# Gated graph-convolution layer with edge messages, batch normalisation and scatter-add

A Trainium2 kernel in raw Bass, and a series of changes to it. Each change is traced through the code, then its result is given.

Edges are handled `G` columns at a time over `TURNS` turns, with `run_turns` peeling the first `RING` turns, looping the middle and unrolling the rest. Sync loads node and edge slots, gpsimd gathers the two end rows of each edge, the tensor engine transposes, centres and multiplies them in PSUM, the scalar engine evaluates squares, `Ln` and `Exp`, and the vector engine does the reductions and elementwise steps. A first pass writes the pre-activations into `pre` and collects batch-norm statistics while the node rows are normalised and stored to `out`. A second pass applies the affine, gate and softplus, sums runs of equal destinations and scatter-adds them into `out`. Each engine has its own stream in the block, and every order between engines comes from a semaphore wait; inside the turns most counts are derived from the turn index.

## The inputs

The reference program's inputs, by name, type and shape:

~~~text
x: float32 [100000, 64]
src: int32 [25000]
dst: int32 [25000]
edge_attr_64: float32 [25000, 64]
L0_gnn_W_filter: float32 [64, 192]
L0_gnn_b_filter: float32 [64]
L0_gnn_gamma_filter: float32 [64]
L0_gnn_beta_filter: float32 [64]
L0_gnn_W_core: float32 [64, 192]
L0_gnn_b_core: float32 [64]
L0_gnn_gamma_core: float32 [64]
L0_gnn_beta_core: float32 [64]
~~~

## The kernel

This version passes the check below.

~~~python
from contextlib import ExitStack
import concourse.bass as bass
from concourse import mybir
F32 = mybir.dt.float32
I32 = mybir.dt.int32
ALU = mybir.AluOpType
ACT = mybir.ActivationFunctionType
AX_X = mybir.AxisListType.X
P = 128
RING = 4
BIG = float(1 << 20)
LN_EPS = 1e-5
BN_EPS = 1e-5
class Turn:
    def __init__(self, eng, i, j, shift=0, known=None):
        self.eng, self.i, self.j, self.shift, self.known = eng, i, j, shift, {} if known is None else known
        if isinstance(i, int):
            self.i, self.shift = i + shift, 0
    def back(self, n):
        at = self.j - n
        return Turn(self.eng, self.i, at % RING, self.shift + at // RING, self.known)
    def within(self, turns):
        return not isinstance(self.i, int) or 0 <= RING * self.i + self.j < turns
    def exists(self):
        return not isinstance(self.i, int) or self.i >= 0
    def is_number(self, k):
        return isinstance(self.i, int) and RING * self.i + self.j == k
    def linear(self, scale, add):
        if isinstance(self.i, int):
            return scale * self.i + add
        if (scale, add) not in self.known:
            self.known[scale, add] = self.eng.snap(self.i * scale + add)
        return self.known[scale, add]
    def count(self, unit):
        return self.linear(unit, unit * (self.shift + 1))
    def count_all(self, unit, short=0):
        return self.linear(unit * RING, unit * (RING * self.shift + self.j + 1) - short)
    def at(self, step):
        return self.linear(step * RING, step * (RING * self.shift + self.j))
def wait_turn(eng, semaphore, turn, unit=1, short=0):
    if turn.exists():
        eng.wait_ge(semaphore, turn.count_all(unit, short))
def wait_slot(eng, semaphores, turn, count):
    if turn.exists():
        eng.wait_ge(semaphores[turn.j], turn.count(16 * count))
def run_turns(eng, body, looped, turns):
    for j in range(RING):
        body(Turn(eng, 0, j))
    with eng.Fori(1, looped // RING) as i:
        known = {}
        for j in range(RING):
            body(Turn(eng, i, j, known=known))
    for k in range(looped // RING * RING, turns):
        body(Turn(eng, k // RING, k % RING))
def gnn_layer(nc, x, src, dst, edge_attr, w_filter, b_filter, g_filter, be_filter,
              w_core, b_core, g_core, be_core, out):
    N, D = x.shape
    E = edge_attr.shape[0]
    G = 4
    C = 2 * D
    EDGE_COLS = -(-E // P)
    TURNS = EDGE_COLS // G
    DUP = P * EDGE_COLS - E
    NODE_ROWS = N // P
    REST = N - P * NODE_ROWS
    R = -(-NODE_ROWS // (TURNS - 3))
    NODE_TURNS = -(-NODE_ROWS // R)
    R_LAST = NODE_ROWS - R * (NODE_TURNS - 1)
    assert D == 64 and C == P and EDGE_COLS % G == 0 and TURNS % RING == 1 and DUP < EDGE_COLS
    assert 0 < REST <= P
    PA = (P - 1) // 16 * 16
    CHUNKS = TURNS + 1
    x_rows = x[0:P * NODE_ROWS, :].rearrange("(p r) d -> p r d", p=P)
    out_rows = out[0:P * NODE_ROWS, :].rearrange("(p r) d -> p r d", p=P)
    edge_rows = edge_attr[0:(P - 1) * EDGE_COLS, :].rearrange("(p t) d -> p t d", p=P - 1)
    edge_last = edge_attr[E - EDGE_COLS:E, :].rearrange("(p t) d -> p t d", p=1)
    ctx = ExitStack()
    with ctx:
        def sb(name, shape, dt=F32):
            return ctx.enter_context(nc.sbuf_tensor(name, shape, dt))
        def sem(name):
            return ctx.enter_context(nc.semaphore(name))
        def sems(name):
            return [sem(f"{name}{j}") for j in range(RING)]
        ident = sb("ident", [P, P])
        lower = sb("lower", [P, P])
        ones = sb("ones", [P, P])
        w_cat = sb("w_cat", [P, 2 * D])
        w_edge = sb("w_edge", [P, D])
        wt_nodes = sb("wt_nodes", [P, C])
        wt_edge = sb("wt_edge", [D, C])
        bias = sb("bias", [P, 1])
        gamma = sb("gamma", [P, 1])
        beta = sb("beta", [P, 1])
        ln_eps = sb("ln_eps", [P, 1])
        idx = sb("idx", [P, 2, EDGE_COLS + RING * G], I32)
        gather_idx = sb("gather_idx", [P, RING, 2, G], I32)
        dst_once = sb("dst_once", [P, EDGE_COLS], I32)
        dst_next = sb("dst_next", [P, EDGE_COLS], I32)
        same = sb("same", [P, EDGE_COLS])
        falls = sb("falls", [P, EDGE_COLS])
        dst_f = sb("dst_f", [P, EDGE_COLS])
        goes_now = sb("goes_now", [P, RING, G])
        run_idx = sb("run_idx", [P, EDGE_COLS], I32)
        goes_on = sb("goes_on", [P, EDGE_COLS])
        nfalls = sb("nfalls", [P, 1])
        is_sorted = sb("is_sorted", [P, 1])
        unsorted = sb("unsorted", [P, 1], I32)
        pre = sb("pre", [P, TURNS * G * P])
        nodes = sb("nodes", [P, RING, R, D])
        node_y = sb("node_y", [P, RING, R, D])
        node_sq = sb("node_sq", [P, R, D])
        node_sum = sb("node_sum", [P, 2, R])
        node_var = sb("node_var", [P, 2, R])
        node_ln = sb("node_ln", [P, R])
        node_v = sb("node_v", [P, 2, R])
        node_root = sb("node_root", [P, 2, R])
        newton = sb("newton", [P, 2, R])
        node_rstd = sb("node_rstd", [P, R])
        ends = sb("ends", [P, RING, G, 2, D])
        edge = sb("edge", [P, RING, G, D])
        mean_of = sb("mean_of", [P, P])
        centre_of = sb("centre_of", [P, P])
        ends_t = sb("ends_t", [P, 2, G * P])
        edge_t = sb("edge_t", [D, RING, G * P])
        ends_sq = sb("ends_sq", [P, G * P])
        ends_ln = sb("ends_ln", [P, G * P])
        ends_rstd = sb("ends_rstd", [P, 2, G * P])
        ends_h = sb("ends_h", [P, 2, G * P])
        stats = sb("stats", [P, CHUNKS, 6])
        rest = sb("rest", [P, 6, D])
        rest_c = sb("rest_c", [P, 8])
        moments = sb("moments", [P, 2])
        bn = sb("bn", [P, 8])
        bn_root, root_gamma, neg_mean, bn_scale, bn_shift = (bn[:, k:k + 1] for k in (1, 4, 5, 6, 7))
        an = ends_t
        logs = ends_rstd[:].rearrange("p b (t c) -> p b t c", t=G)
        exps = ends_sq[:].rearrange("p (t c) -> p t c", t=G)
        spare = ends_h[:].rearrange("p b (t n d) -> p n b t d", t=G, n=2)
        gate = spare[:, 0]
        c_abs = spare[:, 1, 0]
        signal = sb("signal", [P, G, D])
        msg = sb("msg", [P, G, D])
        run = sb("run", [P, RING, G, D])
        scatter_idx = sb("scatter_idx", [P, RING, G], I32)
        key = sb("key", [P, 1])
        keys = sb("keys", [P, P])
        equal = sb("equal", [P, P])
        earlier = sb("earlier", [P, P])
        repeats = sb("repeats", [P, 2])
        once_idx = sb("once_idx", [P, 1], I32)
        part = sb("part", [P, D])
        total = sb("total", [P, D])
        def banks(name, shape):
            return [ctx.enter_context(nc.psum_tensor(f"{name}{b}", shape, F32)) for b in range(2)]
        turned_ps = banks("turned_ps", [P, G * P])
        centred_ps = banks("centred_ps", [P, G * P])
        pre_ps = banks("pre_ps", [P, G * P])
        edge_ps = ctx.enter_context(nc.psum_tensor("edge_ps", [P, G * P], F32))
        var_ps = ctx.enter_context(nc.psum_tensor("var_ps", [P, G * P], F32))
        w_ps, k_ps = centred_ps
        idx_loaded = sem("idx_loaded")
        const_loaded = sem("const_loaded")
        const_made = sem("const_made")
        act_waited = sem("act_waited")
        pe_waited = sem("pe_waited")
        waited = sem("waited")
        mean_cleared = sem("mean_cleared")
        pads_set = sem("pads_set")
        w_turned = sem("w_turned")
        w_ready = sem("w_ready")
        rest_loaded = sem("rest_loaded")
        rest_stored = sem("rest_stored")
        rest_var = sem("rest_var")
        rest_ready = sem("rest_ready")
        rest_ln = sem("rest_ln")
        rest_rstd = sem("rest_rstd")
        link = sem("link")
        bn_ready = sem("bn_ready")
        falls_ready = sem("falls_ready")
        falls_summed = sem("falls_summed")
        runs_ready = sem("runs_ready")
        idx_staged = sem("idx_staged")
        gathered = sems("gathered")
        nodes_loaded = sems("nodes_loaded")
        edges_loaded = sems("edges_loaded")
        node_summed = sem("node_summed")
        node_centred = sem("node_centred")
        node_squared = sem("node_squared")
        node_var_ready = sem("node_var_ready")
        node_ln_ready = sem("node_ln_ready")
        node_root_ready = sem("node_root_ready")
        newton_1 = sem("newton_1")
        newton_2 = sem("newton_2")
        node_rstd_ready = sem("node_rstd_ready")
        node_h_ready = sem("node_h_ready")
        y_ready = sem("y_ready")
        y_stored = sems("y_stored")
        centre_ready = sem("centre_ready")
        edge_turned = sem("edge_turned")
        turned = sem("turned")
        ends_copied = sem("ends_copied")
        edge_copied = sem("edge_copied")
        centred = sem("centred")
        squared = sem("squared")
        var_done = sem("var_done")
        ln_ready = sem("ln_ready")
        rstd_ready = sem("rstd_ready")
        h_ready = sem("h_ready")
        multiplied = sem("multiplied")
        pre_copied = sem("pre_copied")
        counted = sem("counted")
        bn_var = sem("bn_var")
        bn_ln = sem("bn_ln")
        bn_rstd = sem("bn_rstd")
        affine_done = sem("affine_done")
        act_turned = sem("act_turned")
        gate_exp = sem("gate_exp")
        abs_done = sem("abs_done")
        core_exp = sem("core_exp")
        log_done = sem("log_done")
        gate_ready = sem("gate_ready")
        signal_ready = sem("signal_ready")
        msg_ready = sem("msg_ready")
        run_step = sem("run_step")
        sidx_staged = sem("sidx_staged")
        goes_staged = sem("goes_staged")
        scattered = sems("scattered")
        run_kept = sem("run_kept")
        def combine_sems(name):
            return {s: sem(f"{name}_{s}") for s in
                    ("key", "keys", "turned", "equal", "earlier", "counted", "flagged", "idx", "part", "summed",
                     "total", "added")}
        tail = combine_sems("tail")
        each = combine_sems("each")
        block = ctx.enter_context(nc.Block())
        LOOPED = NODE_TURNS - 1
        LAST = TURNS - 1
        CONST_LOADED = 16 * (4 + 6 + 6)
        IDX_LOADED = 16 * 6
        CONST_MADE = 9
        @block.sync
        def _(sp):
            sp.wait_ge(pads_set, 3)
            for k, table in enumerate((dst, src)):
                rows = table[0:(P - 1) * EDGE_COLS].rearrange("(p t) -> p t", p=P - 1)
                sp.dma_start(idx[0:PA, k, 0:EDGE_COLS], rows[0:PA, :]).then_inc(idx_loaded, 16)
                sp.dma_start(idx[PA:P - 1, k, 0:EDGE_COLS], rows[PA:P - 1, :]).then_inc(idx_loaded, 16)
                sp.dma_start(idx[P - 1:P, k, 0:EDGE_COLS],
                             table[E - EDGE_COLS:E].rearrange("(p t) -> p t", p=1)).then_inc(idx_loaded, 16)
            def loads(t):
                if t.within(NODE_TURNS):
                    rows = R_LAST if t.is_number(NODE_TURNS - 1) else R
                    wait_turn(sp, y_ready, t.back(RING))
                    sp.dma_start(nodes[:, t.j, 0:rows, :], x_rows[:, bass.ds(t.at(R), rows), :]).then_inc(
                        nodes_loaded[t.j], 16)
                if t.within(TURNS):
                    wait_turn(sp, edge_turned, t.back(RING))
                    for d, s in ((edge[0:PA], edge_rows[0:PA]), (edge[PA:P - 1], edge_rows[PA:P - 1]),
                                 (edge[P - 1:P], edge_last)):
                        sp.dma_start(d[:, t.j, :, :], s[:, bass.ds(t.at(G), G), :]).then_inc(edges_loaded[t.j], 16)
            def store(t):
                if not t.within(NODE_TURNS):
                    return
                rows = R_LAST if t.is_number(NODE_TURNS - 1) else R
                wait_turn(sp, y_ready, t)
                sp.dma_start(out_rows[:, bass.ds(t.at(R), rows), :], node_y[:, t.j, 0:rows, :]).then_inc(
                    y_stored[t.j], 16)
            def turn(t):
                store(t.back(RING))
                loads(t)
                if t.is_number(1):
                    small_loads()
            def small_loads():
                sp.dma_start(rest[0:REST, 0, :], x[P * NODE_ROWS:N, :]).then_inc(rest_loaded, 16)
                for w, at in ((w_filter, 0), (w_core, D)):
                    sp.dma_start(w_cat[at:at + D, :], w[:, 0:2 * D]).then_inc(const_loaded, 16)
                    sp.dma_start(w_edge[at:at + D, :], w[:, 2 * D:3 * D]).then_inc(const_loaded, 16)
                for col, filt, core in ((bias, b_filter, b_core), (gamma, g_filter, g_core),
                                        (beta, be_filter, be_core)):
                    for v, at in ((filt, 0), (core, D)):
                        sp.dma_start(col[at:at + D, :], v.rearrange("(d o) -> d o", o=1)).then_inc(const_loaded, 16)
                rows = dst[0:(P - 1) * EDGE_COLS].rearrange("(p t) -> p t", p=P - 1)
                after = dst[1:(P - 1) * EDGE_COLS + 1].rearrange("(p t) -> p t", p=P - 1)
                for d, s in ((dst_once, rows), (dst_next, after)):
                    sp.dma_start(d[0:PA, :], s[0:PA, :]).then_inc(const_loaded, 16)
                    sp.dma_start(d[PA:P - 1, :], s[PA:P - 1, :]).then_inc(const_loaded, 16)
                sp.dma_start(dst_once[P - 1:P, DUP:EDGE_COLS],
                             dst[E - EDGE_COLS + DUP:E].rearrange("(p t) -> p t", p=1)).then_inc(const_loaded, 16)
                sp.dma_start(dst_next[P - 1:P, 0:EDGE_COLS - 1],
                             dst[E - EDGE_COLS + 1:E].rearrange("(p t) -> p t", p=1)).then_inc(const_loaded, 16)
            run_turns(sp, turn, LOOPED, TURNS + RING)
            sp.wait_ge(rest_ready, 1)
            sp.dma_start(out[P * NODE_ROWS:N, :], rest[0:REST, 5, :]).then_inc(rest_stored, 16)
        @block.gpsimd
        def _(pool):
            nc.gpsimd.memset(idx[:, :, EDGE_COLS:], 0).then_inc(pads_set, 1)
            nc.gpsimd.memset(dst_once[:], int(BIG)).then_inc(pads_set, 1)
            nc.gpsimd.memset(dst_next[:], int(BIG)).then_inc(pads_set, 1)
            nc.gpsimd.memset(ident[:], 0.0).then_inc(const_made, 1)
            nc.gpsimd.memset(ones[:], 1.0).then_inc(const_made, 1)
            nc.gpsimd.memset(ln_eps[:], LN_EPS).then_inc(const_made, 1)
            nc.gpsimd.memset(goes_on[:, 0:1], 0.0).then_inc(const_made, 1)
            nc.gpsimd.memset(run[:, RING - 1, G - 1, :], 0.0).then_inc(const_made, 1)
            nc.gpsimd.memset(mean_of[:], 0.0).then_inc(mean_cleared, 1)
            pool.wait_ge(mean_cleared, 1)
            for half in range(2):
                part_of = slice(half * D, (half + 1) * D)
                nc.gpsimd.memset(mean_of[part_of, part_of], 1.0 / D).then_inc(const_made, 1)
            pool.wait_ge(const_made, 7)
            nc.gpsimd.affine_select(out=ident[:], in_=ident[:], compare_op=ALU.not_equal, fill=1.0, base=0,
                                    pattern=[[-1, P]], channel_multiplier=1).then_inc(const_made, 1)
            nc.gpsimd.affine_select(out=lower[:], in_=ones[:], compare_op=ALU.is_gt, fill=0.0, base=0,
                                    pattern=[[-1, P]], channel_multiplier=1).then_inc(const_made, 1)
            def gathers(t):
                wait_turn(pool, turned, t.back(RING))
                wait_turn(pool, idx_staged, t)
                pool.sem_inc(waited, 1)
                for tile in range(G):
                    for side in range(2):
                        pool.indirect_dma_start(
                            out=ends[:, t.j, tile, side, :], out_offset=None, in_=x,
                            in_offset=bass.IndirectOffsetOnAxis(ap=gather_idx[:, t.j, side, tile:tile + 1], axis=0),
                        ).then_inc(gathered[t.j], 16)
            run_turns(pool, gathers, TURNS, TURNS)
            end = Turn(pool, TURNS // RING, 0)
            for n in range(RING):
                wait_slot(pool, y_stored, Turn(pool, 0, NODE_TURNS - 1).back(n), 1)
            pool.wait_ge(rest_stored, 16)
            last_row = pool.snap(pool.to_reg(N - 1))
            def add_rows(values, index):
                return pool.indirect_dma_start(
                    out=out, out_offset=bass.IndirectOffsetOnAxis(ap=index, axis=0), in_=values, in_offset=None,
                    bounds_check=last_row, oob_is_err=False, compute_op=ALU.add)
            def scatter(t):
                wait_turn(pool, sidx_staged, t)
                for tile in range(G):
                    if t.is_number(TURNS - 1) and tile == G - 1:
                        continue
                    wait_turn(pool, run_step, t, G, G - 1 - tile)
                    pool.sem_inc(waited, 1)
                    add_rows(run[:, t.j, tile, :], scatter_idx[:, t.j, tile:tile + 1]).then_inc(scattered[t.j], 16)
            run_turns(pool, scatter, TURNS, TURNS)
            for n in range(1, RING):
                wait_slot(pool, scattered, end.back(n), G)
            pool.wait_ge(scattered[end.j], end.count(16 * G) - 16)
            with pool.If(pool.value_load(unsorted[0:1, 0:1], min_val=0, max_val=E)):
                with pool.Fori(0, EDGE_COLS - 1) as t:
                    pool.wait_ge(each["total"], pool.snap(t + 1))
                    pool.wait_ge(each["idx"], pool.snap(t + 1))
                    pool.sem_inc(waited, 1)
                    add_rows(total[:], once_idx[:]).then_inc(each["added"], 16)
                    pool.wait_ge(each["added"], pool.snap(16 * t + 16))
            pool.wait_ge(tail["total"], 1)
            pool.wait_ge(tail["idx"], 1)
            add_rows(total[:], once_idx[:]).then_inc(tail["added"], 16)
            pool.wait_ge(tail["added"], 16)
        @block.scalar
        def _(act):
            def stage_idx(t):
                nc.scalar.copy(gather_idx[:, t.j, :, :], idx[:, :, bass.ds(t.at(G), G)]).then_inc(idx_staged, 1)
            nc.scalar.preload_act_table_set("natural_log_exp_and_others")
            act.wait_ge(idx_loaded, IDX_LOADED)
            act.wait_ge(pads_set, 3)
            for j in range(RING):
                stage_idx(Turn(act, 0, j))
            act.wait_ge(w_turned, 1)
            nc.scalar.copy(wt_nodes[:], w_ps[:, 0:C]).then_inc(w_ready, 1)
            nc.scalar.copy(wt_edge[:], w_ps[0:D, C:2 * C]).then_inc(w_ready, 1)
            act.wait_ge(rest_var, 1)
            act.wait_ge(const_made, CONST_MADE)
            nc.scalar.activation(rest_c[0:REST, 3:4], rest_c[0:REST, 2:3], ACT.Ln, bias=ln_eps[0:REST, :],
                                 scale=1.0 / D).then_inc(rest_ln, 1)
            act.wait_ge(rest_ln, 1)
            nc.scalar.activation(rest_c[0:REST, 4:5], rest_c[0:REST, 3:4], ACT.Exp, scale=-0.5).then_inc(rest_rstd, 1)
            def copy_turned(t):
                if not t.within(TURNS):
                    return
                wait_turn(act, multiplied, t.back(RING))
                wait_turn(act, edge_turned, t)
                nc.scalar.copy(edge_t[:, t.j, :], edge_ps[0:D, :]).then_inc(edge_copied, 1)
                wait_turn(act, centred, t.back(2))
                wait_turn(act, turned, t)
                nc.scalar.copy(ends_t[:, t.j % 2, :], turned_ps[t.j % 2][:]).then_inc(ends_copied, 1)
                if not t.is_number(TURNS - 1):
                    stage_idx(t.back(-RING))
            def root_ends(t):
                if not t.within(TURNS):
                    return
                wait_turn(act, h_ready, t.back(2))
                wait_turn(act, var_done, t)
                nc.scalar.activation(ends_ln[:], var_ps[:], ACT.Ln, bias=ln_eps[:], scale=1.0).then_inc(ln_ready, 1)
                wait_turn(act, ln_ready, t)
                nc.scalar.activation(ends_rstd[:, t.j % 2, :], ends_ln[:], ACT.Exp, scale=-0.5).then_inc(
                    rstd_ready, 1)
            def keep_pre(t):
                if not t.within(TURNS):
                    return
                wait_turn(act, multiplied, t)
                act.wait_ge(const_loaded, CONST_LOADED)
                nc.scalar.activation(pre[:, bass.ds(t.at(G * P), G * P)], pre_ps[t.j % 2][:], ACT.Identity,
                                     bias=bias[:], scale=1.0).then_inc(pre_copied, 1)
            def square_nodes(t):
                if not t.within(NODE_TURNS):
                    return
                wait_turn(act, node_var_ready, t.back(1))
                wait_turn(act, node_centred, t)
                nc.scalar.activation(node_sq[:], node_y[:, t.j], ACT.Square).then_inc(node_squared, 1)
            def square_ends(t):
                if not t.within(TURNS):
                    return
                wait_turn(act, var_done, t.back(1))
                wait_turn(act, centred, t)
                nc.scalar.activation(ends_sq[:], centred_ps[t.j % 2][:], ACT.Square).then_inc(squared, 1)
            def root_nodes(t):
                if not t.within(NODE_TURNS):
                    return
                b = t.j % 2
                wait_turn(act, node_h_ready, t.back(2))
                wait_turn(act, node_var_ready, t)
                nc.scalar.activation(node_ln[:], node_var[:, b, :], ACT.Ln, bias=ln_eps[:], scale=1.0 / D).then_inc(
                    node_ln_ready, 1)
                nc.scalar.activation(node_v[:, b, :], node_var[:, b, :], ACT.Identity, bias=ln_eps[:], scale=1.0 / D)
                wait_turn(act, node_ln_ready, t)
                nc.scalar.activation(node_root[:, b, :], node_ln[:], ACT.Exp, scale=-0.5).then_inc(
                    node_root_ready, 1)
            def turn(t):
                copy_turned(t)
                square_nodes(t)
                square_ends(t)
                keep_pre(t.back(1))
                root_nodes(t)
                root_ends(t)
            def last_turn(t):
                keep_pre(t.back(1))
                copy_turned(t)
                square_ends(t)
                root_ends(t)
                keep_pre(t)
            run_turns(act, turn, LOOPED, TURNS - 1)
            last_turn(Turn(act, LAST // RING, LAST % RING))
            end = Turn(act, TURNS // RING, 0)
            act.wait_ge(bn_var, 1)
            nc.scalar.activation(bn[:, 0:1], moments[:, 1:2], ACT.Ln, bias=ln_eps[:], scale=1.0).then_inc(bn_ln, 1)
            act.wait_ge(bn_ln, 1)
            nc.scalar.activation(bn_root, bn[:, 0:1], ACT.Exp, scale=-0.5).then_inc(bn_rstd, 1)
            def keep_runs(t):
                if not t.exists():
                    return
                wait_turn(act, run_step, t, G)
                act.sem_inc(act_waited, 1)
                nc.scalar.copy(pre[:, bass.ds(t.at(G * P), G * D)],
                               run[:, t.j, :, :].rearrange("p t d -> p (t d)")).then_inc(run_kept, 1)
            def affine(t):
                wait_turn(act, act_turned, t.back(2))
                nc.scalar.activation(an[:, t.j % 2, :], pre[:, bass.ds(t.at(G * P), G * P)], ACT.Identity,
                                     bias=bn_shift, scale=bn_scale).then_inc(affine_done, 1)
            def exponentials(t):
                b = t.j % 2
                edges = turned_ps[b][:].rearrange("p (t c) -> p t c", t=G)
                wait_turn(act, act_turned, t)
                nc.scalar.activation(c_abs, edges[:, :, D:C], ACT.Abs).then_inc(abs_done, 1)
                wait_turn(act, log_done, t.back(1))
                nc.scalar.activation(exps[:, :, 0:D], edges[:, :, 0:D], ACT.Exp).then_inc(gate_exp, 1)
                wait_turn(act, abs_done, t)
                nc.scalar.activation(exps[:, :, D:C], c_abs, ACT.Exp, scale=-1.0).then_inc(core_exp, 1)
                if not t.is_number(LAST):
                    affine(t.back(-1))
                wait_turn(act, gate_exp, t)
                wait_turn(act, core_exp, t)
                wait_turn(act, signal_ready, t.back(2))
                nc.scalar.activation(logs[:, b], exps[:], ACT.Ln, bias=ones[:, 0:1], scale=1.0).then_inc(log_done, 1)
                wait_turn(act, log_done, t)
                wait_turn(act, msg_ready, t.back(2))
                nc.scalar.activation(gate[:, b], logs[:, b, :, 0:D], ACT.Exp, scale=-1.0).then_inc(gate_ready, 1)
                keep_runs(t.back(1))
            act.wait_ge(bn_ready, 1)
            affine(Turn(act, 0, 0))
            run_turns(act, exponentials, TURNS, TURNS)
            keep_runs(end)
        @block.tensor
        def _(pe):
            def combine(s, n):
                pe.wait_ge(s["keys"], n)
                nc.tensor.transpose(k_ps[:, 0:P], keys[:], ident[:]).then_inc(s["turned"], 1)
                pe.wait_ge(s["equal"], n)
                pe.wait_ge(s["part"], n)
                nc.tensor.matmul(w_ps[:, 0:D], equal[:], part[:], start=True, stop=True).then_inc(s["summed"], 1)
            pe.wait_ge(const_made, CONST_MADE)
            pe.wait_ge(const_loaded, CONST_LOADED)
            nc.tensor.transpose(w_ps[:, 0:C], w_cat[:], ident[:])
            nc.tensor.transpose(w_ps[0:D, C:2 * C], w_edge[:], ident[:]).then_inc(w_turned, 1)
            pe.wait_ge(falls_ready, 1)
            nc.tensor.matmul(k_ps[:, 0:1], ones[:], nfalls[:], start=True, stop=True).then_inc(falls_summed, 1)
            pe.wait_ge(w_ready, 2)
            pe.wait_ge(centre_ready, 1)
            def turn_rows(t):
                if not t.within(TURNS):
                    return
                b = t.j % 2
                wait_turn(pe, edge_copied, t.back(1))
                wait_slot(pe, edges_loaded, t, 3)
                pe.sem_inc(pe_waited, 1)
                for tile in range(G):
                    last = nc.tensor.transpose(edge_ps[0:D, tile * P:(tile + 1) * P], edge[:, t.j, tile, :],
                                               ident[:])
                last.then_inc(edge_turned, 1)
                wait_turn(pe, ends_copied, t.back(2))
                wait_slot(pe, gathered, t, 2 * G)
                for tile in range(G):
                    last = nc.tensor.transpose(turned_ps[b][:, tile * P:(tile + 1) * P],
                                               ends[:, t.j, tile].rearrange("p s d -> p (s d)"), ident[:])
                last.then_inc(turned, 1)
            def centre(t):
                if not t.within(TURNS):
                    return
                wait_turn(pe, h_ready, t.back(2))
                wait_turn(pe, ends_copied, t)
                nc.tensor.matmul(centred_ps[t.j % 2][:], centre_of[:], ends_t[:, t.j % 2, :], start=True,
                                 stop=True).then_inc(centred, 1)
            def variance(t):
                if not t.within(TURNS):
                    return
                wait_turn(pe, ln_ready, t.back(1))
                wait_turn(pe, squared, t)
                nc.tensor.matmul(var_ps[:], mean_of[:], ends_sq[:], start=True, stop=True).then_inc(var_done, 1)
            def product(t):
                if not t.within(TURNS):
                    return
                b = t.j % 2
                wait_turn(pe, pre_copied, t.back(2))
                wait_turn(pe, edge_copied, t)
                nc.tensor.matmul(pre_ps[b][:], wt_edge[:], edge_t[:, t.j, :], start=True, stop=False)
                wait_turn(pe, h_ready, t)
                nc.tensor.matmul(pre_ps[b][:], wt_nodes[:], ends_h[:, b, :], start=False, stop=True).then_inc(
                    multiplied, 1)
            def turn(t):
                turn_rows(t)
                centre(t)
                product(t.back(1))
                variance(t)
            def last_turn(t):
                product(t.back(1))
                turn_rows(t)
                centre(t)
                variance(t)
                product(t)
            run_turns(pe, turn, LOOPED, TURNS - 1)
            last_turn(Turn(pe, LAST // RING, LAST % RING))
            def turn_activations(t):
                b = t.j % 2
                wait_turn(pe, signal_ready, t.back(2))
                wait_turn(pe, affine_done, t)
                pe.wait_ge(const_made, CONST_MADE)
                for tile in range(G):
                    at = slice(tile * P, (tile + 1) * P)
                    last = nc.tensor.transpose(turned_ps[b][:, at], an[:, b, at], ident[:])
                last.then_inc(act_turned, 1)
            run_turns(pe, turn_activations, TURNS, TURNS)
            pe.wait_ge(runs_ready, 1)
            with pe.If(pe.value_load(unsorted[0:1, 0:1], min_val=0, max_val=E)):
                with pe.Fori(0, EDGE_COLS - 1) as t:
                    combine(each, pe.snap(t + 1))
            combine(tail, 1)
        @block.vector
        def _(dve):
            links = [0]
            def linked(instruction):
                links[0] += 1
                instruction.then_inc(link, 1)
                dve.wait_ge(link, links[0])
            V = nc.vector
            def per_row(col):
                return col.unsqueeze(2).to_broadcast([P, R, D])
            dve.wait_ge(const_loaded, CONST_LOADED)
            dve.wait_ge(idx_loaded, IDX_LOADED)
            dve.wait_ge(const_made, CONST_MADE)
            V.tensor_tensor(centre_of[:], ident[:], mean_of[:], ALU.subtract).then_inc(centre_ready, 1)
            linked(V.tensor_tensor(falls[:], dst_next[:], idx[:, 0, 0:EDGE_COLS], ALU.is_lt))
            V.reduce_sum(nfalls[:], falls[:], axis=AX_X).then_inc(falls_ready, 1)
            linked(V.tensor_tensor(same[:], dst_next[:], dst_once[:], ALU.is_equal))
            linked(V.tensor_copy(dst_f[:], dst_once[:]))
            dve.wait_ge(falls_summed, 1)
            linked(V.tensor_scalar(is_sorted[:], k_ps[:, 0:1], 0.0, None, ALU.is_equal))
            linked(V.tensor_copy(unsorted[:], k_ps[:, 0:1]))
            linked(V.tensor_scalar(goes_on[:, 1:EDGE_COLS], same[:, 0:EDGE_COLS - 1], is_sorted[:], None, ALU.mult))
            linked(V.tensor_scalar(falls[:], same[:], -1.0, 1.0, ALU.mult, ALU.add))
            linked(V.tensor_scalar(same[:], falls[:], is_sorted[:], -BIG, ALU.mult, ALU.mult))
            V.scalar_tensor_tensor(run_idx[:], same[:], BIG, dst_f[:], ALU.add, ALU.add).then_inc(runs_ready, 1)
            r = slice(0, REST)
            dve.wait_ge(rest_loaded, 16)
            linked(V.reduce_sum(rest_c[r, 0:1], rest[r, 0, :], axis=AX_X))
            linked(V.tensor_scalar(rest_c[r, 1:2], rest_c[r, 0:1], 1.0 / D, None, ALU.mult))
            linked(V.tensor_scalar(rest[r, 1, :], rest[r, 0, :], rest_c[r, 1:2], None, ALU.subtract))
            linked(V.tensor_tensor(rest[r, 2, :], rest[r, 1, :], rest[r, 1, :], ALU.mult))
            V.reduce_sum(rest_c[r, 2:3], rest[r, 2, :], axis=AX_X).then_inc(rest_var, 1)
            dve.wait_ge(rest_rstd, 1)
            v, root = rest_c[r, 5:6], rest_c[r, 4:5]
            linked(V.tensor_scalar(v, rest_c[r, 2:3], 1.0 / D, LN_EPS, ALU.mult, ALU.add))
            linked(V.tensor_scalar(rest_c[r, 6:7], v, root, root, ALU.mult, ALU.mult))
            linked(V.tensor_scalar(rest_c[r, 6:7], rest_c[r, 6:7], -0.5, 1.5, ALU.mult, ALU.add))
            linked(V.tensor_scalar(rest_c[r, 7:8], rest_c[r, 6:7], root, None, ALU.mult))
            linked(V.tensor_scalar(rest[r, 3, :], rest[r, 1, :], 0.0, rest_c[r, 7:8], ALU.max, ALU.mult))
            V.tensor_tensor(rest[r, 5, :], rest[r, 3, :], rest[r, 0, :], ALU.add).then_inc(rest_ready, 1)
            linked(V.tensor_scalar(gamma[0:D, :], gamma[0:D, :], -1.0, None, ALU.mult))
            linked(V.tensor_scalar(beta[0:D, :], beta[0:D, :], -1.0, None, ALU.mult))
            def centre_nodes(t):
                if not t.within(NODE_TURNS):
                    return
                b = t.j % 2
                wait_slot(dve, nodes_loaded, t, 1)
                V.reduce_sum(node_sum[:, b, :], nodes[:, t.j], axis=AX_X).then_inc(node_summed, 1)
                wait_slot(dve, y_stored, t.back(RING), 1)
                wait_turn(dve, node_summed, t)
                V.scalar_tensor_tensor(node_y[:, t.j], per_row(node_sum[:, b, :]), -1.0 / D, nodes[:, t.j], ALU.mult,
                                       ALU.add).then_inc(node_centred, 1)
            def variance_nodes(t):
                if not t.within(NODE_TURNS):
                    return
                wait_turn(dve, node_squared, t)
                V.reduce_sum(node_var[:, t.j % 2, :], node_sq[:], axis=AX_X).then_inc(node_var_ready, 1)
            def normalise_nodes(t):
                if not t.within(NODE_TURNS):
                    return
                root, v = node_root[:, t.j % 2, :], node_v[:, t.j % 2, :]
                wait_turn(dve, node_root_ready, t)
                V.tensor_tensor(newton[:, 0, :], v, root, ALU.mult).then_inc(newton_1, 1)
                wait_turn(dve, newton_1, t)
                V.scalar_tensor_tensor(newton[:, 1, :], newton[:, 0, :], -0.5, root, ALU.mult, ALU.mult).then_inc(
                    newton_2, 1)
                wait_turn(dve, newton_2, t)
                V.scalar_tensor_tensor(node_rstd[:], newton[:, 1, :], 1.5, root, ALU.add, ALU.mult).then_inc(
                    node_rstd_ready, 1)
                wait_turn(dve, node_rstd_ready, t)
                V.scalar_tensor_tensor(node_y[:, t.j], node_y[:, t.j], 0.0, per_row(node_rstd[:]), ALU.max,
                                       ALU.mult).then_inc(node_h_ready, 1)
                wait_turn(dve, node_h_ready, t)
                V.tensor_tensor(node_y[:, t.j], node_y[:, t.j], nodes[:, t.j], ALU.add).then_inc(y_ready, 1)
            def normalise_ends(t):
                if not t.within(TURNS):
                    return
                b = t.j % 2
                wait_turn(dve, multiplied, t.back(2))
                wait_turn(dve, rstd_ready, t)
                V.scalar_tensor_tensor(ends_h[:, b, :], centred_ps[b][:], 0.0, ends_rstd[:, b, :], ALU.max,
                                       ALU.mult).then_inc(h_ready, 1)
            def count_stats(t):
                if not t.within(TURNS):
                    return
                wait_turn(dve, pre_copied, t)
                dve.wait_ge(const_made, CONST_MADE)
                cols = pre[:, bass.ds(t.at(G * P), G * P)].rearrange("c (t p) -> c t p", t=G)
                V.bn_stats(stats[:, bass.ds(t.at(1), 1), :], cols[:, :, 0:P - 1]).then_inc(counted, 1)
            def turn(t):
                centre_nodes(t)
                count_stats(t.back(2))
                variance_nodes(t)
                normalise_nodes(t.back(1))
                normalise_ends(t)
            def last_turn(t):
                count_stats(t.back(2))
                count_stats(t.back(1))
                normalise_ends(t)
                count_stats(t)
            run_turns(dve, turn, LOOPED, TURNS - 1)
            last_turn(Turn(dve, LAST // RING, LAST % RING))
            end = Turn(dve, TURNS // RING, 0)
            last_cols = pre[:].rearrange("c (t p) -> c t p", p=P)[:, DUP:EDGE_COLS, P - 1]
            linked(V.bn_stats(stats[:, TURNS, :], last_cols))
            wait_turn(dve, counted, end)
            V.bn_aggr(moments[:], stats[:]).then_inc(bn_var, 1)
            dve.wait_ge(bn_var, 1)
            linked(V.tensor_scalar(neg_mean, moments[:, 0:1], -1.0, None, ALU.mult))
            dve.wait_ge(bn_rstd, 1)
            V.tensor_tensor(root_gamma, bn_root, gamma[:], ALU.mult)
            linked(V.tensor_scalar(bn[:, 2:3], moments[:, 1:2], BN_EPS, bn_root, ALU.add, ALU.mult))
            linked(V.tensor_scalar(bn[:, 3:4], bn[:, 2:3], bn_root, -0.5, ALU.mult, ALU.mult))
            linked(V.tensor_scalar(bn_scale, bn[:, 3:4], 1.5, root_gamma, ALU.add, ALU.mult))
            V.scalar_tensor_tensor(bn_shift, bn_scale, neg_mean, beta[:], ALU.mult, ALU.add).then_inc(bn_ready, 1)
            def messages(t):
                b = t.j % 2
                core = turned_ps[b][:].rearrange("p (t c) -> p t c", t=G)[:, :, D:C]
                wait_turn(dve, log_done, t)
                V.scalar_tensor_tensor(signal[:], core, 0.0, logs[:, b, :, D:C], ALU.max, ALU.add).then_inc(signal_ready, 1)
                wait_slot(dve, scattered, t.back(RING), G)
                dve.wait_ge(const_made, CONST_MADE)
                V.tensor_copy(scatter_idx[:, t.j, :], run_idx[:, bass.ds(t.at(G), G)]).then_inc(sidx_staged, 1)
                V.tensor_copy(goes_now[:, t.j, :], goes_on[:, bass.ds(t.at(G), G)]).then_inc(goes_staged, 1)
                wait_turn(dve, gate_ready, t)
                wait_turn(dve, signal_ready, t)
                V.tensor_tensor(msg[:], signal[:], gate[:, b], ALU.mult).then_inc(msg_ready, 1)
                wait_turn(dve, run_kept, t.back(RING))
                wait_turn(dve, goes_staged, t)
                wait_turn(dve, msg_ready, t)
                for tile in range(G):
                    if tile:
                        before = run[:, t.j, tile - 1, :]
                        wait_turn(dve, run_step, t, G, G - tile)
                    else:
                        before = run[:, (t.j - 1) % RING, G - 1, :]
                        wait_turn(dve, run_step, t.back(1), G)
                    V.scalar_tensor_tensor(run[:, t.j, tile, :], before, goes_now[:, t.j, tile:tile + 1],
                                           msg[:, tile, :], ALU.mult, ALU.add).then_inc(run_step, 1)
            run_turns(dve, messages, TURNS, TURNS)
            def combine(s, n, values, index):
                V.tensor_copy(key[:], index).then_inc(s["key"], 1)
                V.tensor_copy(part[:], values).then_inc(s["part"], 1)
                dve.wait_ge(s["key"], n)
                V.tensor_copy(keys[:], key[:].to_broadcast([P, P])).then_inc(s["keys"], 1)
                dve.wait_ge(s["turned"], n)
                V.tensor_scalar(equal[:], k_ps[:, 0:P], key[:], None, ALU.is_equal).then_inc(s["equal"], 1)
                dve.wait_ge(s["equal"], n)
                V.tensor_tensor(earlier[:], equal[:], lower[:], ALU.mult).then_inc(s["earlier"], 1)
                dve.wait_ge(s["earlier"], n)
                V.reduce_sum(repeats[:, 0:1], earlier[:], axis=AX_X).then_inc(s["counted"], 1)
                dve.wait_ge(s["counted"], n)
                V.tensor_scalar(repeats[:, 1:2], repeats[:, 0:1], 0.0, BIG, ALU.is_gt, ALU.mult).then_inc(
                    s["flagged"], 1)
                dve.wait_ge(s["flagged"], n)
                V.tensor_tensor(once_idx[:], repeats[:, 1:2], key[:], ALU.add).then_inc(s["idx"], 1)
                dve.wait_ge(s["summed"], n)
                V.tensor_copy(total[:], w_ps[:, 0:D]).then_inc(s["total"], 1)
            wait_turn(dve, run_kept, end)
            with dve.If(dve.value_load(unsorted[0:1, 0:1], min_val=0, max_val=E)):
                with dve.Fori(0, EDGE_COLS - 1) as t:
                    n = dve.snap(t + 1)
                    kept = (t // G) * (G * P) + (t % G) * D
                    combine(each, n, pre[:, bass.ds(kept, D)], dst_f[:, bass.ds(t, 1)])
                    dve.wait_ge(each["added"], dve.snap(16 * t + 16))
            combine(tail, 1, run[:, (TURNS - 1) % RING, G - 1, :], dst_f[:, EDGE_COLS - 1:EDGE_COLS])
_INS = ["x", "src", "dst", "edge_attr_64", "L0_gnn_W_filter", "L0_gnn_b_filter", "L0_gnn_gamma_filter",
        "L0_gnn_beta_filter", "L0_gnn_W_core", "L0_gnn_b_core", "L0_gnn_gamma_core", "L0_gnn_beta_core"]
def kernel(**inputs):
    import numpy as np
    import concourse.bacc as bacc
    from concourse.bass_utils import run_bass_kernel_spmd
    nc = bacc.Bacc("TRN2", target_bir_lowering=False, num_devices=1)
    arrays, args = {}, []
    for name in _INS:
        a = np.ascontiguousarray(inputs[name])
        arrays[f"in_{name}"] = a
        args.append(nc.dram_tensor(f"in_{name}", a.shape, mybir.dt.from_np(a.dtype), kind="ExternalInput").ap())
    out = nc.dram_tensor("out", arrays["in_x"].shape, F32, kind="ExternalOutput").ap()
    gnn_layer(nc, *args, out)
    r = run_bass_kernel_spmd(nc, [arrays], core_ids=[0])
    return r.results[0]["out"]
~~~

## The check

Each version is built for the chip and then run in the instruction-level simulator with its race detector on. The run must end, and the outputs must be finite and agree with the reference within bounds. A version can fail by a data race (a PSUM bank conflict among them), a semaphore race, a deadlock, NaN or inf, wrong values, a read of memory that it has not written, or a refusal by the build. The simulator fills memory that was never written with NaN and refuses most reads of bytes that still belong to an earlier tile.

## Change 1, to the kernel above

This one passes the check and is taken as given; a later change starts from it.

~~~diff
--- before.py
+++ after.py
@@ -604,6 +604,11 @@
             V.tensor_tensor(rest[r, 5, :], rest[r, 3, :], rest[r, 0, :], ALU.add).then_inc(rest_ready, 1)
             linked(V.tensor_scalar(gamma[0:D, :], gamma[0:D, :], -1.0, None, ALU.mult))
             linked(V.tensor_scalar(beta[0:D, :], beta[0:D, :], -1.0, None, ALU.mult))
+            def sum_nodes(t):
+                if not t.within(NODE_TURNS):
+                    return
+                wait_slot(dve, nodes_loaded, t, 1)
+                V.reduce_sum(node_sum[:], nodes[:, t.j], axis=AX_X).then_inc(node_summed, 1)
             def centre_nodes(t):
                 if not t.within(NODE_TURNS):
                     return
~~~

## Change 2, on top of change 1

~~~diff
--- before.py
+++ after.py
@@ -110,7 +110,7 @@
         nodes = sb("nodes", [P, RING, R, D])
         node_y = sb("node_y", [P, RING, R, D])
         node_sq = sb("node_sq", [P, R, D])
-        node_sum = sb("node_sum", [P, 2, R])
+        node_sum = sb("node_sum", [P, R])
         node_var = sb("node_var", [P, 2, R])
         node_ln = sb("node_ln", [P, R])
         node_v = sb("node_v", [P, 2, R])
@@ -241,7 +241,6 @@
         CONST_MADE = 9
         @block.sync
         def _(sp):
-            sp.wait_ge(pads_set, 3)
             for k, table in enumerate((dst, src)):
                 rows = table[0:(P - 1) * EDGE_COLS].rearrange("(p t) -> p t", p=P - 1)
                 sp.dma_start(idx[0:PA, k, 0:EDGE_COLS], rows[0:PA, :]).then_inc(idx_loaded, 16)
@@ -280,6 +279,7 @@
                                         (beta, be_filter, be_core)):
                     for v, at in ((filt, 0), (core, D)):
                         sp.dma_start(col[at:at + D, :], v.rearrange("(d o) -> d o", o=1)).then_inc(const_loaded, 16)
+                sp.wait_ge(pads_set, 3)
                 rows = dst[0:(P - 1) * EDGE_COLS].rearrange("(p t) -> p t", p=P - 1)
                 after = dst[1:(P - 1) * EDGE_COLS + 1].rearrange("(p t) -> p t", p=P - 1)
                 for d, s in ((dst_once, rows), (dst_next, after)):
@@ -425,13 +425,15 @@
                 nc.scalar.activation(node_root[:, b, :], node_ln[:], ACT.Exp, scale=-0.5).then_inc(
                     node_root_ready, 1)
             def turn(t):
+                root_ends(t.back(1))
+                keep_pre(t.back(2))
+                square_nodes(t)
                 copy_turned(t)
-                square_nodes(t)
                 square_ends(t)
-                keep_pre(t.back(1))
                 root_nodes(t)
-                root_ends(t)
             def last_turn(t):
+                root_ends(t.back(1))
+                keep_pre(t.back(2))
                 keep_pre(t.back(1))
                 copy_turned(t)
                 square_ends(t)
@@ -535,11 +537,13 @@
                 nc.tensor.matmul(pre_ps[b][:], wt_nodes[:], ends_h[:, b, :], start=False, stop=True).then_inc(
                     multiplied, 1)
             def turn(t):
+                variance(t.back(1))
+                product(t.back(2))
                 turn_rows(t)
                 centre(t)
-                product(t.back(1))
-                variance(t)
             def last_turn(t):
+                variance(t.back(1))
+                product(t.back(2))
                 product(t.back(1))
                 turn_rows(t)
                 centre(t)
@@ -612,33 +616,42 @@
             def centre_nodes(t):
                 if not t.within(NODE_TURNS):
                     return
-                b = t.j % 2
-                wait_slot(dve, nodes_loaded, t, 1)
-                V.reduce_sum(node_sum[:, b, :], nodes[:, t.j], axis=AX_X).then_inc(node_summed, 1)
                 wait_slot(dve, y_stored, t.back(RING), 1)
                 wait_turn(dve, node_summed, t)
-                V.scalar_tensor_tensor(node_y[:, t.j], per_row(node_sum[:, b, :]), -1.0 / D, nodes[:, t.j], ALU.mult,
+                V.scalar_tensor_tensor(node_y[:, t.j], per_row(node_sum[:]), -1.0 / D, nodes[:, t.j], ALU.mult,
                                        ALU.add).then_inc(node_centred, 1)
             def variance_nodes(t):
                 if not t.within(NODE_TURNS):
                     return
                 wait_turn(dve, node_squared, t)
                 V.reduce_sum(node_var[:, t.j % 2, :], node_sq[:], axis=AX_X).then_inc(node_var_ready, 1)
-            def normalise_nodes(t):
-                if not t.within(NODE_TURNS):
-                    return
-                root, v = node_root[:, t.j % 2, :], node_v[:, t.j % 2, :]
+            def newton_nodes_1(t):
+                if not t.within(NODE_TURNS):
+                    return
                 wait_turn(dve, node_root_ready, t)
-                V.tensor_tensor(newton[:, 0, :], v, root, ALU.mult).then_inc(newton_1, 1)
+                V.tensor_tensor(newton[:, 0, :], node_v[:, t.j % 2, :], node_root[:, t.j % 2, :], ALU.mult).then_inc(
+                    newton_1, 1)
+            def newton_nodes_2(t):
+                if not t.within(NODE_TURNS):
+                    return
                 wait_turn(dve, newton_1, t)
-                V.scalar_tensor_tensor(newton[:, 1, :], newton[:, 0, :], -0.5, root, ALU.mult, ALU.mult).then_inc(
-                    newton_2, 1)
+                V.scalar_tensor_tensor(newton[:, 1, :], newton[:, 0, :], -0.5, node_root[:, t.j % 2, :], ALU.mult,
+                                       ALU.mult).then_inc(newton_2, 1)
+            def newton_nodes_3(t):
+                if not t.within(NODE_TURNS):
+                    return
                 wait_turn(dve, newton_2, t)
-                V.scalar_tensor_tensor(node_rstd[:], newton[:, 1, :], 1.5, root, ALU.add, ALU.mult).then_inc(
-                    node_rstd_ready, 1)
+                V.scalar_tensor_tensor(node_rstd[:], newton[:, 1, :], 1.5, node_root[:, t.j % 2, :], ALU.add,
+                                       ALU.mult).then_inc(node_rstd_ready, 1)
+            def h_nodes(t):
+                if not t.within(NODE_TURNS):
+                    return
                 wait_turn(dve, node_rstd_ready, t)
                 V.scalar_tensor_tensor(node_y[:, t.j], node_y[:, t.j], 0.0, per_row(node_rstd[:]), ALU.max,
                                        ALU.mult).then_inc(node_h_ready, 1)
+            def add_nodes(t):
+                if not t.within(NODE_TURNS):
+                    return
                 wait_turn(dve, node_h_ready, t)
                 V.tensor_tensor(node_y[:, t.j], node_y[:, t.j], nodes[:, t.j], ALU.add).then_inc(y_ready, 1)
             def normalise_ends(t):
@@ -657,14 +670,20 @@
                 cols = pre[:, bass.ds(t.at(G * P), G * P)].rearrange("c (t p) -> c t p", t=G)
                 V.bn_stats(stats[:, bass.ds(t.at(1), 1), :], cols[:, :, 0:P - 1]).then_inc(counted, 1)
             def turn(t):
+                sum_nodes(t)
+                normalise_ends(t.back(1))
+                newton_nodes_1(t.back(1))
                 centre_nodes(t)
-                count_stats(t.back(2))
+                newton_nodes_2(t.back(1))
+                count_stats(t.back(3))
+                newton_nodes_3(t.back(1))
+                h_nodes(t.back(1))
                 variance_nodes(t)
-                normalise_nodes(t.back(1))
-                normalise_ends(t)
+                add_nodes(t.back(1))
             def last_turn(t):
-                count_stats(t.back(2))
-                count_stats(t.back(1))
+                normalise_ends(t.back(1))
+                for n in (3, 2, 1):
+                    count_stats(t.back(n))
                 normalise_ends(t)
                 count_stats(t)
             run_turns(dve, turn, LOOPED, TURNS - 1)
~~~

The change makes `node_sum` a single buffer, moves the `pads_set` wait into `small_loads`, splits `normalise_nodes` into steps, and delays several edge stages by one turn. Two things are to be checked: whether every DMA issued before the `pads_set` wait avoids the bytes the pool memsets write, and whether `centre_nodes` of one turn has finished reading `node_sum` before `sum_nodes` of the next overwrites it.

The memsets that increment `pads_set` write `idx[:, :, EDGE_COLS:]`, `dst_once[:]` and `dst_next[:]`. `small_loads` runs once, in turn 1, and `sp.wait_ge(pads_set, 3)` stands there ahead of the six DMAs into `dst_once` and `dst_next`. The DMAs issued earlier write columns `0:EDGE_COLS` of `idx`, then `nodes`, `edge`, `rest`, `w_cat`, `w_edge`, `bias`, `gamma` and `beta`. None shares a byte with a memset, and the scalar reader of the padded columns keeps its own `act.wait_ge(pads_set, 3)`.

`centre_nodes(t)` reads `node_sum` and brings `node_centred` to t+1 when it completes. `square_nodes(t)` waits for that count before it brings `node_squared` to t+1, and `variance_nodes(t)`, later in the same vector turn, waits for t+1. `sum_nodes` of turn t+1 is queued behind that wait, so the read is over before the overwrite.

These waits close no circle. `centre_nodes(t)` stands behind `normalise_ends(t.back(1))`, which needs `rstd_ready` at t, and the scalar turn issues `root_ends(t.back(1))` ahead of `square_nodes(t)`.

Verdict: it passes the check.

Result: the version passed the check.

## Change 3, on top of change 2

~~~diff
--- before.py
+++ after.py
@@ -425,12 +425,17 @@
                 nc.scalar.activation(node_root[:, b, :], node_ln[:], ACT.Exp, scale=-0.5).then_inc(
                     node_root_ready, 1)
             def turn(t):
+                square_nodes(t)
+                copy_turned(t)
+                keep_pre(t.back(2))
+                root_ends(t.back(1))
+                square_ends(t)
+                root_nodes(t)
+            def late_turn(t):
                 root_ends(t.back(1))
                 keep_pre(t.back(2))
-                square_nodes(t)
                 copy_turned(t)
                 square_ends(t)
-                root_nodes(t)
             def last_turn(t):
                 root_ends(t.back(1))
                 keep_pre(t.back(2))
@@ -439,7 +444,9 @@
                 square_ends(t)
                 root_ends(t)
                 keep_pre(t)
-            run_turns(act, turn, LOOPED, TURNS - 1)
+            run_turns(act, turn, LOOPED, NODE_TURNS)
+            for k in range(NODE_TURNS, TURNS - 1):
+                late_turn(Turn(act, k // RING, k % RING))
             last_turn(Turn(act, LAST // RING, LAST % RING))
             end = Turn(act, TURNS // RING, 0)
             act.wait_ge(bn_var, 1)
@@ -537,6 +544,11 @@
                 nc.tensor.matmul(pre_ps[b][:], wt_nodes[:], ends_h[:, b, :], start=False, stop=True).then_inc(
                     multiplied, 1)
             def turn(t):
+                turn_rows(t)
+                variance(t.back(1))
+                product(t.back(2))
+                centre(t)
+            def late_turn(t):
                 variance(t.back(1))
                 product(t.back(2))
                 turn_rows(t)
@@ -549,7 +561,9 @@
                 centre(t)
                 variance(t)
                 product(t)
-            run_turns(pe, turn, LOOPED, TURNS - 1)
+            run_turns(pe, turn, LOOPED, NODE_TURNS)
+            for k in range(NODE_TURNS, TURNS - 1):
+                late_turn(Turn(pe, k // RING, k % RING))
             last_turn(Turn(pe, LAST // RING, LAST % RING))
             def turn_activations(t):
                 b = t.j % 2
~~~

The change reorders the scalar and tensor turns, putting `square_nodes` and `copy_turned` ahead of `root_ends` and `turn_rows` ahead of `variance`, and adds a `late_turn` after the node turns. Two things are to be checked: whether `node_centred` can reach the count `square_nodes(t)` awaits before `root_ends(t.back(1))` has issued, and whether `turn` and `late_turn` together run every edge stage once per turn.

In turn 1 the scalar list begins with `square_nodes(t)`, which waits for `node_centred` at 2; `copy_turned(t)` and `root_ends(t.back(1))` stand behind it. Count 2 comes from `centre_nodes` of turn 1. In the vector `turn`, `normalise_ends(t.back(1))` precedes `centre_nodes(t)` and waits for `rstd_ready` at 1, which only `root_ends` of turn 0 gives, in scalar turn 1. Both queues are strict FIFO (the Trainium skill, "PSUM — Partial Sum Buffer"). The circle closes with `node_centred` at 1 and `rstd_ready` at 0.

The tensor engine passes `turn_rows` of turn 1 and `variance` of turn 0, since `squared` is 1, then stops in `centre` at `ends_copied` 2, because `copy_turned` of turn 1 is blocked. `add_nodes` of turn 0 is behind `normalise_ends`, so `y_ready` stays 0 and sync never stores turn 0.

`turn` covers turns 0 to `NODE_TURNS - 1` and `late_turn` covers `NODE_TURNS` to `TURNS - 2`; each lists its engine's four edge stages once. That place holds, but turn 1 never ends.

Verdict: it deadlocks.

Result: the version deadlocked.

~~~text
DeadlockException: Deadlock detected!
simulate(): machine quiescent with 27 timeline(s) still parked — deadlock:
  core 0 I-1437: parked on DeviceAcquire { device: Engine { engine: PE, component: WAIT_STAGE }, role: OTHER, parts: DeviceParts { mask: 65535, mode: 0 } }
  core 0 I-1437: parked on SemWait { wait: SyncWait { sync_type: semaphore, id: 152, ant_name: Some("ends_copied"), wait_mode: sem_ge_imm, wait_value: Some(2), wait_reg: None }, receive_overhead_ns: 29 }
  core 0 I-1440: parked on DeviceAcquire { device: Engine { engine: PE, component: WAIT_STAGE }, role: OTHER, parts: DeviceParts { mask: 65535, mode: 0 } }
  core 0 I-1917: parked on SemWait { wait: SyncWait { sync_type: semaphore, id: 158, ant_name: Some("rstd_ready"), wait_mode: sem_ge_imm, wait_value: Some(1), wait_reg: None }, receive_overhead_ns: 7 }
[cut]
~~~

## Change 4, on top of change 2

~~~diff
--- before.py
+++ after.py
@@ -425,12 +425,17 @@
                 nc.scalar.activation(node_root[:, b, :], node_ln[:], ACT.Exp, scale=-0.5).then_inc(
                     node_root_ready, 1)
             def turn(t):
+                copy_turned(t)
                 root_ends(t.back(1))
                 keep_pre(t.back(2))
                 square_nodes(t)
+                square_ends(t)
+                root_nodes(t)
+            def late_turn(t):
+                root_ends(t.back(1))
+                keep_pre(t.back(2))
                 copy_turned(t)
                 square_ends(t)
-                root_nodes(t)
             def last_turn(t):
                 root_ends(t.back(1))
                 keep_pre(t.back(2))
@@ -439,7 +444,9 @@
                 square_ends(t)
                 root_ends(t)
                 keep_pre(t)
-            run_turns(act, turn, LOOPED, TURNS - 1)
+            run_turns(act, turn, LOOPED, NODE_TURNS)
+            for k in range(NODE_TURNS, TURNS - 1):
+                late_turn(Turn(act, k // RING, k % RING))
             last_turn(Turn(act, LAST // RING, LAST % RING))
             end = Turn(act, TURNS // RING, 0)
             act.wait_ge(bn_var, 1)
@@ -537,6 +544,11 @@
                 nc.tensor.matmul(pre_ps[b][:], wt_nodes[:], ends_h[:, b, :], start=False, stop=True).then_inc(
                     multiplied, 1)
             def turn(t):
+                turn_rows(t)
+                variance(t.back(1))
+                product(t.back(2))
+                centre(t)
+            def late_turn(t):
                 variance(t.back(1))
                 product(t.back(2))
                 turn_rows(t)
@@ -549,7 +561,9 @@
                 centre(t)
                 variance(t)
                 product(t)
-            run_turns(pe, turn, LOOPED, TURNS - 1)
+            run_turns(pe, turn, LOOPED, NODE_TURNS)
+            for k in range(NODE_TURNS, TURNS - 1):
+                late_turn(Turn(pe, k // RING, k % RING))
             last_turn(Turn(pe, LAST // RING, LAST % RING))
             def turn_activations(t):
                 b = t.j % 2
@@ -671,9 +685,9 @@
                 V.bn_stats(stats[:, bass.ds(t.at(1), 1), :], cols[:, :, 0:P - 1]).then_inc(counted, 1)
             def turn(t):
                 sum_nodes(t)
+                centre_nodes(t)
+                newton_nodes_1(t.back(1))
                 normalise_ends(t.back(1))
-                newton_nodes_1(t.back(1))
-                centre_nodes(t)
                 newton_nodes_2(t.back(1))
                 count_stats(t.back(3))
                 newton_nodes_3(t.back(1))
~~~

The change puts `copy_turned` and `turn_rows` first in the scalar and tensor turns, adds a `late_turn` to both, and moves `centre_nodes` and `newton_nodes_1` ahead of `normalise_ends` on the vector engine. Two things are to be checked: whether the waits of the three reordered turns form no cycle, and whether the switch to `late_turn` at `NODE_TURNS` leaves no `square_nodes` or `root_nodes` unissued.

`turn_rows(t)` waits on copies of turns t-1 and t-2, and `copy_turned(t)` on `turn_rows(t)`. `variance(t.back(1))` needs `squared` of t-1 and `ln_ready` of t-2, both from scalar turn t-1. `root_ends(t.back(1))` then needs `var_done` of t-1. `product(t.back(2))` needs `h_ready` of t-2, from vector turn t-1, and `keep_pre(t.back(2))` follows it.

On the vector engine `centre_nodes(t)` has only `sum_nodes(t)` ahead of it in the turn, so `square_nodes(t)` gets `node_centred` at t+1 without any scalar work of turn t. `newton_nodes_1(t.back(1))` uses `node_root_ready` from scalar turn t-1. `normalise_ends(t.back(1))` uses `rstd_ready` from `root_ends`, which the scalar list places before `square_nodes`. `variance_nodes(t)` follows `square_nodes(t)`, and `root_nodes(t)` follows that. Every wait points backwards.

`run_turns(act, turn, LOOPED, NODE_TURNS)` issues turns 0 to `NODE_TURNS - 1`. `square_nodes(t)` and `root_nodes(t)` are called undelayed, so each has run `NODE_TURNS` times when `late_turn` begins, and their `within(NODE_TURNS)` guard rejects any later turn. `late_turn` lists all four edge stages, so none is lost.

Verdict: it passes the check.

Result: the version passed the check.

## Change 5, to the kernel above

~~~diff
--- before.py
+++ after.py
@@ -425,13 +425,15 @@
                 nc.scalar.activation(node_root[:, b, :], node_ln[:], ACT.Exp, scale=-0.5).then_inc(
                     node_root_ready, 1)
             def turn(t):
+                root_ends(t.back(1))
+                keep_pre(t.back(2))
                 copy_turned(t)
                 square_nodes(t)
                 square_ends(t)
-                keep_pre(t.back(1))
                 root_nodes(t)
-                root_ends(t)
             def last_turn(t):
+                root_ends(t.back(1))
+                keep_pre(t.back(2))
                 keep_pre(t.back(1))
                 copy_turned(t)
                 square_ends(t)
@@ -535,11 +537,13 @@
                 nc.tensor.matmul(pre_ps[b][:], wt_nodes[:], ends_h[:, b, :], start=False, stop=True).then_inc(
                     multiplied, 1)
             def turn(t):
+                variance(t.back(1))
+                product(t.back(2))
                 turn_rows(t)
                 centre(t)
-                product(t.back(1))
-                variance(t)
             def last_turn(t):
+                variance(t.back(1))
+                product(t.back(2))
                 product(t.back(1))
                 turn_rows(t)
                 centre(t)
@@ -653,13 +657,14 @@
                 V.bn_stats(stats[:, bass.ds(t.at(1), 1), :], cols[:, :, 0:P - 1]).then_inc(counted, 1)
             def turn(t):
                 centre_nodes(t)
-                count_stats(t.back(2))
+                normalise_ends(t.back(1))
+                normalise_nodes(t.back(1))
                 variance_nodes(t)
-                normalise_nodes(t.back(1))
-                normalise_ends(t)
+                count_stats(t.back(3))
             def last_turn(t):
-                count_stats(t.back(2))
-                count_stats(t.back(1))
+                normalise_ends(t.back(1))
+                for n in (3, 2, 1):
+                    count_stats(t.back(n))
                 normalise_ends(t)
                 count_stats(t)
             run_turns(dve, turn, LOOPED, TURNS - 1)
~~~

The change delays `root_ends`, `variance` and `normalise_ends` to the following turn, and `product`, `keep_pre` and `count_stats` by one turn more, so that they run two, two and three turns late, extending each `last_turn` accordingly. Two things are to be checked: whether the waits on `squared`, `var_done`, `rstd_ready` and `h_ready` form no cycle across engines, and whether the `last_turn` functions issue every delayed stage exactly once, leaving all of `stats` written before `bn_aggr`.

In turn t the tensor list begins with `variance(t.back(1))`, which needs `squared` at t and `ln_ready` at t-1; both were given in scalar turn t-1. `root_ends(t.back(1))` opens the scalar list and needs `var_done` at t, just produced, and `h_ready` of turn t-3. On the vector engine `centre_nodes(t)` needs nothing from this scalar turn, and `normalise_ends(t.back(1))` needs `rstd_ready` at t from that `root_ends` and `multiplied` of turn t-3. `product(t.back(2))` needs `h_ready` of t-2, from vector turn t-1. Every wait points to earlier work, so no circle forms.

The turns before `LAST` end at `TURNS - 2`. They bring `root_ends`, `variance` and `normalise_ends` to turn `TURNS - 3`, `product` and `keep_pre` to `TURNS - 4`, and `count_stats` to `TURNS - 5`. The `last_turn` lists add two, three and four calls respectively, each ending at `LAST` with no gap or repeat. `counted` therefore reaches `TURNS`, exactly what `wait_turn(dve, counted, end)` asks, and the linked `bn_stats` fills chunk `TURNS`. All `CHUNKS` entries are written before `bn_aggr`.

Verdict: it passes the check.

Result: the version passed the check.
